# A change to a kernel

A Trainium2 kernel in raw Bass. Each change is traced through the code before it is run; then its result is given, and at the end why.

## The inputs

From the reference program:

~~~python
kernel_name = 'mk_gnn_preln_d2_gnn_r8_2fd842'
~~~

The reference program's inputs, by name, type and shape:

~~~text
x: float32 [6250, 128]
src: int32 [200000]
dst: int32 [200000]
edge_attr_128: float32 [200000, 128]
edge_weight: float32 [200000]
L0_gnn_W: float32 [128, 128]
L0_gnn_a: float32 [1, 256]
L1_gnn_W1: float32 [3, 128, 128]
L1_gnn_b1: float32 [3, 128]
L1_gnn_g_mlp: float32 [3, 128]
L1_gnn_be_mlp: float32 [3, 128]
L1_gnn_W2: float32 [3, 128, 128]
L1_gnn_b2: float32 [3, 128]
L1_gnn_g_out: float32 [3, 128]
L1_gnn_be_out: float32 [3, 128]
~~~

## The kernel

This version passes the check below. Parts that the changes do not touch are left out, as marked.

~~~python
from contextlib import ExitStack
import concourse.bass as bass
from concourse import mybir
ALU = mybir.AluOpType
ACT = mybir.ActivationFunctionType
AX = mybir.AxisListType
# ... lines 7 to 12 stand in the diff
NODES = 6250
EDGES = 200000
LAYERS = 3
BLOCKS = -(-NODES // P)
LAST = NODES - (BLOCKS - 1) * P
COLS = BLOCKS * P
CHUNK = 512
CHUNKS = -(-COLS // CHUNK)
BY_CHUNK = CHUNK // P
TAIL_BLOCKS = 3
SETTLE = 9
PART_LEAD = 2
ELU_AT = 5
TAIL_FROM = BLOCKS - TAIL_BLOCKS
# ... lines 27 to 32 stand in the diff
BY_BANK = CHUNK // ROW
FILLS = -(-BLOCKS // BY_BANK)
# ... lines 35 to 60 left out
G_TILES = 7
G_CHUNKS = BLOCKS // G_TILES
G_HALVES = 2 * G_CHUNKS
BUCKETS = 36
BANK = (0, 1, 2, 3, 4, 0, 1, 5, 2, 3, 0, 1, 4, 5)
HOT = (0, 1, 2, 3, 0, 1, 2)
BANKS, HOTS = max(BANK) + 1, max(HOT) + 1
def since(places):
# ... lines 69 to 77 stand in the diff
WINDOW_AT = 2
LOAD_AT = 6
# ... lines 80 to 82 left out
BY_UNIT = G_CHUNKS
G_UNITS = G_HALVES // BY_UNIT
# ... lines 85 to 87 left out
UNITS = WHOLE_UNITS + 1
# ... lines 89 to 92 left out
U_WINDOW = 64
OTHERS = GROUPS - BUCKETS
FAR_LOADED = 16 * (6 + 1 + REST_U + 2 + T - 1 - TAIL_T)
STEP = 1
# ... lines 97 to 109 left out
def build(nc, x, src, dst, edge_attr, edge_weight, W, a, W1, b1, g_mlp, be_mlp, W2, b2, g_out, be_out, out):
    ctx = ExitStack()
    with ctx:
        def sb(name, shape, dt=F32):
            return ctx.enter_context(nc.sbuf_tensor(name, shape, dt))
        def sem(name):
            return ctx.enter_context(nc.semaphore(name))
        att_rows = nc.dram_tensor("att_rows", (ATT_ROWS, PARTS * ROW), BF16).ap()
# ... lines 118 to 121 left out
        gin_rows = [nc.dram_tensor(f"gin_rows{n}", (NODES, D), F32).ap() for n in range(LAYERS)]
# ... lines 123 to 129 left out
        nodes = sb("nodes", [P, BLOCKS, D])
# ... lines 131 to 140 left out
        ident = sb("ident", [P, P])
# ... lines 142 to 145 left out
        lane_one = sb("lane_one", [P, 1])
# ... lines 147 to 152 left out
        stat = sb("stat", [P, 7, BLOCKS])
        ln = sb("ln", [P, BLOCKS, 6])
        ln_mv = sb("ln_mv", [P, BLOCKS, 2])
# ... lines 156 to 176 left out
        def placed(name, shape, dt, at):
            size = (2 if dt == BF16 else 4)
            for n in shape[1:]:
                size *= n
            end = at + -(-size // 32) * 32
            assert OVER <= at and end <= TOP, (name, at, end)
            return nc.alloc_sbuf_tensor_at(name, shape, dt, offset=at), end
        SORTED_AT = TOP - 42528
        low, at = placed("low", [P, 2, BLOCKS * GROUPS], F32, SORTED_AT)
        abuf, at = placed("abuf", [P, 2, HALF_T, D], F32, at)
        ridx, at = placed("ridx", [P, GROUPS, T], I32, at)
        att, at = placed("att", [P, BLOCKS, ROW], F32, SORTED_AT)
        unit_dst, at = placed("unit_dst", [P, UNITS, U], F32, at)
        far_by_group, at = placed("far_by_group", [P, OTHERS, T], F32, at)
        assert at <= TOP - 6368
        row_part = ridx[:, :, :].bitcast(F32)
        fld, at = placed("fld", [P, FIELDS, GROUPS, T], BF16, OVER)
        iota_b, at = placed("iota_b", [P, BLOCKS, T], BF16, at)
        hi_bf, at = placed("hi_bf", [P, GROUPS, T], BF16, at)
# ... lines 196 to 198 left out
        src_i, at = placed("src_i", [P, GROUPS, T], I32, SORT_AT)
        dst_i, at = placed("dst_i", [P, GROUPS, T], I32, at)
        wgt, at = placed("wgt", [P, GROUPS, T], F32, at)
        part_i, LAST_AT = placed("part_i", [P, GROUPS, T], I32, at)
        last_part, at = placed("last_part", [P, BLOCKS, ROW], BF16, LAST_AT)
        assert at <= SORTED_AT, (at, SORTED_AT, nc.sbuf_base)
        blk_hot = []
        at = SORT_AT
# ... lines 207 to 209 left out
        scan, at = placed("scan", [P, BLOCKS, OH_T], BF16, at)
        keep_mask, at = placed("keep_mask", [P, BLOCKS, OH_T], BF16, at)
        first_hot, at = placed("pos_hot0", [P, T, P], BF16, at)
        assert at <= LAST_AT, (at, LAST_AT)
        second_hot, at = placed("pos_hot1", [P, T, P], BF16, WORK_AT)
        pos_hot = (first_hot, second_hot)
        second_field, at = placed("field1", [P, FIELDS * BLOCKS, T], BF16, at)
        field = (sums[:, COLUMNS:COLUMNS + FIELDS * BLOCKS * T // 2].bitcast(BF16).rearrange("p (f t) -> p f t", t=T), second_field)
        stage, at = placed("stage", [P, 2, P], F32, at)
# ... lines 219 to 223 left out
        turned_hot, at = placed("turned_hot", [P, 2, GROUPS * P], BF16, OVER)
        val, at = placed("val", [P, A_SLOTS, A_TILES, SUM], F32, at)
        src_hot, at = placed("src_hot", [P, A_SLOTS, A_TILES, P], F32, at)
        h_win, at = placed("h_win", [P, GROUPS, PARTS * ROW], BF16, at)
        z, at = placed("z", [P, 3, A_SLOTS, A_TILES], F32, at)
        lx, at = placed("lx", [P, STEP, ROW], F32, at)
        ly, at = placed("ly", [P, STEP, ROW], F32, at)
        lhot, at = placed("lhot", [P, STEP, P], F32, at)
        lidx, at = placed("lidx", [P, 4, STEP], I32, at)
        lsm, at = placed("lsm", [P, 5, STEP], F32, at)
        own, at = placed("own", [P, TAIL_BLOCKS, D], F32, at)
        elu, at = placed("elu", [P, TAIL_BLOCKS, D], F32, at)
        places, at = placed("places", [P, GROUPS + 1], F32, at)
        list_f, at = placed("list_f", [1, GROUPS + 1], F32, at)
# ... lines 238 to 252 stand in the diff
        attr = sums[:, 0:COLS].rearrange("p (b d) -> p b d", d=D)
        left_over = sums[:, 0:COLUMNS].rearrange("p (g t) -> p g t", t=T)
        two_parts = agg0[:, 0:BLOCKS * ROW].bitcast(BF16).rearrange("p (b t c) -> p b t c", t=2, c=ROW)
        low_lo, low_w = low[:, 0, :], low[:, 1, :]
        ps = ctx.enter_context(nc.psum_tensor("ps", [P, 8, CHUNK], F32))
# ... lines 258 to 263 left out
        s_var, s_std, s_scaled = sem("variance_ready"), sem("deviation_ready"), sem("scale_ready")
        s_normed = [sem(f"normed{n}") for n in range(2)]
        s_turned, s_copied = sem("turned"), sem("turned_copied")
        TURNS = {t: k * CHUNKS for k, t in enumerate(["att_in", "gin_in"] + [f"gin_out{n}" for n in range(LAYERS)])}
# ... lines 268 to 279 left out
        s_thot, s_given, s_zl, s_ez, s_e = sem("turned_hot_ready"), sem("rows_given"), sem("leaky_ready"), sem("exp_ready"), sem("e_ready")
        s_shot, s_val, s_added, s_kept = sem("src_hot_ready"), sem("val_ready"), sem("val_summed"), sem("block_kept")
# ... lines 282 to 290 stand in the diff
        s_ug, s_ua = [sem(f"unit_gathered{k}") for k in range(2)], [sem(f"unit_attr_loaded{k}") for k in range(2)]
        s_uraw, s_umsg, s_uhot, s_usum, s_uagg = sem("unit_raw_ready"), sem("unit_message_ready"), sem("unit_hot_ready"), sem("unit_used"), sem("unit_added")
        s_lg = [{t: sem(f"gleft_{t}{n}") for t in ("loaded", "gathered", "raw", "msg", "hot", "win", "added", "done")} for n in range(LAYERS)]
        s_left_added = sem("left_messages_added")
        s_mm, s_mmk, s_mmv = sem("product"), sem("product_kept"), sem("product_kept_by_dve")
        s_bnv, s_bns, s_bnp, s_act = sem("bn_var"), sem("bn_std"), sem("bn_scale"), sem("normed_kept")
        s_out = sem("own_rows_loaded_then_out_stored")
# ... lines 298 to 301 left out
        def rows_of(t, c):
# ... lines 303 to 308 stand in the diff
            return [(b, LAST if b == BLOCKS - 1 else P) for b in range(4 * c, min(4 * c + 4, BLOCKS))]
        def chunks_before(n, m):
            return (2 * n + m) * CHUNKS
        def kept_by_dve(m, c):
            return m == 1 and c % 3 != 1
        def wait_kept(eng, n, m, c):
# ... lines 315 to 317 left out
            eng.wait_ge(s_mmv if by_dve else s_mmk, count)
        PIECES = ((0, 13), (13, 25), (25, 37), (37, BLOCKS))
        LEFT_READY, LAST_READY = (1, 2, 4, 6), (3, 5, 7, 8)
        ALL_ROWS = 16 * (2 * len(PIECES) + 1)
        def left_of(n):
            begin, end = PIECES[n]
# ... lines 324 to 341 left out
        def normed(eng, c):
            if c % 2 == 0:
                eng.wait_ge(s_normed[1], c // 2 + 1)
            else:
                eng.wait_ge(s_normed[0], CHUNKS + c // 2 + 1)
# ... lines 347 to 355 left out
        def of_place(n, g, k, whole, rest):
            p = half_place(k)
            of_layer = whole * len(range(p, UNITS, 2)) + (rest - whole if (UNITS - 1) % 2 == p else 0)
            last = rest if isinstance(g, int) and unit(g, k) == UNITS - 1 else whole
# ... lines 360 to 366 left out
        def window_at(reg):
# ... lines 368 to 379 stand in the diff
            sp.dma_start(nodes[0:LAST, BLOCKS - 1, :], x[whole:NODES]).then_inc(s_nodes, 16)
# ... lines 381 to 419 left out
            rows = att_rows[0:COLS].rearrange("(b p) c -> p b c", p=P)
            sp.dma_start(att_rows[COLS:ATT_ROWS], zeros[:, 0:PARTS * ROW // 2].bitcast(BF16)).then_inc(s_att_row, 16)
            def store_first(n):
                begin, end = PIECES[n]
# ... lines 424 to 466 left out
            def load_left(columns, done, freed):
                most = listed(rounds_i, slice(0, 1), GROUPS + 1)
                with sp.Fori(0, most) as j:
                    g, steps = listed(group_i, bass.ds(j, 1), GROUPS), listed(steps_i, bass.ds(j, 1), STEPS)
                    with sp.Fori(0, steps) as s:
                        sp.wait_ge(freed, STEPS * j + s + 1)
                        with nc.allow_non_contiguous_dma(reason="one edge to a partition"):
                            for to, of in columns:
                                sp.dma_start(to, of[:, bass.ds(g * T + s * STEP, STEP)]).then_inc(done, 16)
            load_left(((lidx[:, 0, :], left_src), (lidx[:, 1, :], left_dst), (lsm[:, 0, :], left_w), (lsm[:, 1, :], left_u)),
# ... lines 477 to 490 stand in the diff
                             slots[at, :, c * G_TILES * D:(c + 1) * G_TILES * D].rearrange("o p e -> (o p) e")).then_inc(s_attr[c], 16)
            def load_unit(n, i, k):
                sp.wait_ge(s_usum, n * UNITS + unit(i, k) - 1 + 2)
                u = unit(i, k)
                if isinstance(i, int) and u == UNITS - 1:
# ... lines 496 to 498 left out
                else:
                    of = edge_attr[UNITS_AT:REST_AT].rearrange("(u p k) d -> u p (k d)", p=P, k=U)
                    of = of[slice(u, u + 1) if isinstance(u, int) else bass.ds(u, 1)]
                    sp.dma_start(unit_attr[:, half_place(k), :, :].rearrange("p k d -> p (k d)"), of.rearrange("o p e -> (o p) e")).then_inc(s_ua[half_place(k)], 16)
            def load_group(n, i):
                for h in range(G_HALVES):
                    if h % 2 == 0:
                        load_chunk(n, i, h // 2)
                    if h % BY_UNIT == LOAD_AT and unit_at(i, h) is not None:
# ... lines 508 to 516 stand in the diff
                load_group(n, BUCKETS - 1)
                load_left(((gidx[:, 0, :], left_src), (gidx[:, 1, :], left_dst), (gidx[:, 2, :], left_eid), (gsm[:, 0, :], left_v)),
# ... lines 519 to 528 stand in the diff
            pool.memset(ident[:, :], 1.0)
            pool.memset(tri[:, :], 1.0).then_inc(s_const, 1)
            pool.wait_ge(s_const, 1)
            pool.affine_select(out=ident[:, :], in_=ident[:, :], compare_op=ALU.is_equal, fill=0.0,
# ... lines 533 to 548 left out
            for k in range(3):
                first = P - 2 * BLOCKS if k == 0 else 0
# ... lines 551 to 571 left out
            def gather_left(gathers, ready, each, done):
                most = listed(rounds_i, slice(0, 1), GROUPS + 1)
                with pool.Fori(0, most) as j:
                    steps = listed(steps_i, bass.ds(j, 1), STEPS)
                    with pool.Fori(0, steps) as s:
                        pool.wait_ge(ready, 16 * each * (STEPS * j + s + 1))
                        pool.sem_inc(s_pool, 1)
                        for k in range(STEP):
                            for to, of, idx in gathers:
                                pool.indirect_dma_start(out=to[:, k, :], out_offset=None, in_=of,
                                                        in_offset=bass.IndirectOffsetOnAxis(ap=idx[:, k:k + 1], axis=0)).then_inc(done, 16)
# ... lines 583 to 587 left out
            pool.wait_ge(s_kept, LEFT_AT + 2)
# ... lines 589 to 600 stand in the diff
                            gather_left(((gx, gin_rows[n], gidx[:, 0, :]), (gy, edge_attr, gidx[:, 2, :])), s_lg[n]["loaded"], 4, s_lg[n]["gathered"])
                        u = unit(i, k)
                        pool.wait_ge(s_uraw, n * UNITS + u - 1 + 2)
                        for t in range(tiles_of(i, k)):
                            half = G_HALVES * i + BY_UNIT * k + t - GATHER_LEAD
                            pool.wait_ge(s_used, G_HALVES * (n * BUCKETS + 1) + half)
                            pool.indirect_dma_start(out=unit_x[:, half_place(k), t, :], out_offset=None, in_=gin_rows[n],
                                                    in_offset=bass.IndirectOffsetOnAxis(ap=unit_src[:, u, t:t + 1], axis=0)).then_inc(s_ug[half_place(k)], 16)
        @block.scalar
        def _(act):
            act.wait_ge(s_w_turned, 1)
            act.activation(W_turned[:, :], ps[:, 7, 0:D], ACT.Copy).then_inc(s_w_kept, 1)
            act.wait_ge(s_w_turned, 2)
            act.activation(W_sb[:, D:ROW], ps[:, 7, 0:2], ACT.Copy).then_inc(s_w_kept, 1)
# ... lines 615 to 737 left out
            for c in range(A_CHUNKS):
                weigh(BLOCKS - 1, c, False)
                if c == ELU_AT:
                    settle(BLOCKS - 1 - LEFT_AT, False)
                    act.dma_start(own[:, :, :], h_rows[TAIL_FROM * P:COLS, 0:D].rearrange("(b p) c -> p b c", p=P)).then_inc(s_out, 16)
            act.wait_ge(s_elu, TAIL_FROM + 2)
            act.activation(elu[:, :, :], sums_of(TAIL_FROM, BLOCKS)[:, :, 0:D], ACT.Exp).then_inc(s_expm, 1)
            act.wait_ge(s_var, 2)
            act.activation(stat[:, 4, :], stat[:, 3, :], ACT.Sqrt).then_inc(s_std, 1)
# ... lines 747 to 753 stand in the diff
                w = width(c)
# ... lines 755 to 781 stand in the diff
                    act.activation(attr[:, first:first + tiles, :], attr[:, first:first + tiles, :], ACT.Relu).then_inc(s_msg, 1)
                def message_of_unit(i, k):
                    tiles = tiles_of(i, k)
                    act.wait_ge(s_uraw, n * UNITS + unit(i, k) + 1 + 2)
                    act.activation(unit_attr[:, half_place(k), 0:tiles, :], unit_attr[:, half_place(k), 0:tiles, :], ACT.Relu).then_inc(s_umsg, 1)
                def left_message():
                    with act.Fori(0, listed(rounds_i, slice(0, 1), GROUPS + 1)) as j:
# ... lines 789 to 807 stand in the diff
                group_of(BUCKETS - 1)
                def keep(m, c):
                    to, w = (flat, agg)[m], width(c)
                    act.wait_ge(s_mm, chunks_before(n, m) + c + 1)
                    act.activation(to[:, c * CHUNK:c * CHUNK + w], ps[:, 4 + c % 4, 0:w], ACT.Identity,
                                   bias=par[:, 3 * m, n:n + 1]).then_inc(s_mmk, 1)
                def normalise(m, c):
                    to, w = (flat, agg)[m], width(c)
# ... lines 816 to 821 stand in the diff
                    act.wait_ge(s_bnv, 2 * n + m + 1)
                    act.activation(bn_t[:, 1:2], bn_t[:, 0:1], ACT.Sqrt).then_inc(s_bns, 1)
                    act.wait_ge(s_bnp, 2 * n + m + 1)
                    for c in range(CHUNKS):
# ... lines 826 to 835 stand in the diff
            def link(ins):
                steps[0] += 1
                ins.then_inc(s_step, 1)
                vec.wait_ge(s_step, steps[0])
            def moments(begin):
                for b in range(begin, BLOCKS):
                    ins = vec.bn_stats(ln[:, b, :], nodes[:, b, :])
# ... lines 843 to 846 left out
                vec.tensor_scalar(stat[:, 3, :], ln_mv[:, :, 1], LN_EPS, None, ALU.add).then_inc(s_var, 1)
            vec.memset(zeros[:, :], 0.0)
            vec.memset(nodes[96:P, BLOCKS - 1, :], 0.0).then_inc(s_pad, 1)
# ... lines 850 to 904 left out
            def leave(n):
                begin, end = PIECES[n]
# ... lines 907 to 910 left out
            def last_of(n):
                begin, end = PIECES[n]
# ... lines 913 to 1006 left out
            def settle(p, c):
# ... lines 1008 to 1010 left out
                rows, total = sums[:, at], sums[:, slice(p * SUM + D, p * SUM + SUM) if isinstance(p, int) else bass.ds(p * SUM + D, 1)]
                node = nodes[:, slice(p, p + 1) if isinstance(p, int) else bass.ds(p, 1), :].rearrange("p o d -> p (o d)")
                done = SETTLE * p
# ... lines 1014 to 1099 left out
            vec.sem_inc(s_la["done"], 1)
            vec.wait_ge(s_list, 1)
            with vec.Fori(0, listed(rounds_i, slice(0, 1), GROUPS + 1)) as j:
                windows = listed(windows_i, bass.ds(j, 1), BLOCKS)
                with vec.Fori(0, listed(steps_i, bass.ds(j, 1), STEPS)) as s:
# ... lines 1105 to 1115 left out
                    with vec.Fori(0, windows) as w:
# ... lines 1117 to 1120 left out
                        part = sums[:, bass.ds(w * SUM, SUM)]
                        vec.tensor_tensor(part, part, ps[:, 7, 0:SUM], ALU.add).then_inc(s_la["added"], 1)
                        vec.wait_ge(s_la["added"], BLOCKS * q + w + 1)
                    vec.sem_inc(s_la["done"], 1)
# ... lines 1125 to 1131 left out
            rows = sums_of(TAIL_FROM, BLOCKS)
# ... lines 1133 to 1147 left out
            link(vec.tensor_tensor(nodes[:, of, :], nodes[:, of, :], elu[:, :, :], ALU.add))
# ... lines 1149 to 1151 left out
            link(vec.reciprocal(stat[:, 5, :], stat[:, 4, :]))
            vec.scalar_tensor_tensor(stat[:, 6, :], ln_mv[:, :, 0], -1.0, stat[:, 5, :], ALU.mult, ALU.mult).then_inc(s_scaled, 1)
            vec.memset(agg[:, NODES:AGG_COLS], 0.0)
# ... lines 1155 to 1164 stand in the diff
            vec.sem_inc(s_agg, 1)
            vec.sem_inc(s_uraw, 2)
            vec.sem_inc(s_uagg, 1)
            vec.sem_inc(s_used, G_HALVES)
# ... lines 1169 to 1187 stand in the diff
                    vec.wait_ge(s_used, halves_before + G_HALVES * g + 2 * c + 2 - 2 * HOT_SINCE[c] + G_HALVES)
                    vec.tensor_tensor(dst_hot[:, HOT[c], :, :], iota_one[:, :].unsqueeze(1).to_broadcast([P, G_TILES, P]),
                                      dl.rearrange("p o b -> p (o b)").unsqueeze(2).to_broadcast([P, G_TILES, P]), ALU.is_equal).then_inc(s_dhot, 1)
                def add_attributes(i, h):
                    first, tiles = half_of(h)
                    if h % 2 == 0:
                        vec.wait_ge(s_attr[h // 2], 16 * (n * BUCKETS + i + 1))
                    vec.wait_ge(s_gath, halves_before + G_HALVES * i + h + 1 + G_HALVES)
                    vec.tensor_tensor(attr[:, first:first + tiles, :], ps[:, BANK[h], 0:tiles * D].rearrange("p (b d) -> p b d", d=D),
                                      attr[:, first:first + tiles, :], ALU.add).then_inc(s_pre, 1)
                def add_window(g):
                    vec.wait_ge(s_used, halves_before + G_HALVES * (g + 1) + G_HALVES)
                    base = vec.value_load(base_i[0:1, slice(g, g + 1) if isinstance(g, int) else bass.ds(g, 1)], min_val=0, max_val=NODES - 1)
                    part = agg[:, bass.ds(window_at(base), WINDOW)]
                    vec.tensor_tensor(part, part, ps[:, 7, 0:WINDOW], ALU.add).then_inc(s_agg, 1)
                def add_unit(i, k):
                    u, tiles = unit(i, k), tiles_of(i, k)
# ... lines 1205 to 1212 left out
                def add_unit_window(i, k):
# ... lines 1214 to 1217 left out
                    part = agg[:, bass.ds(window_at(base), U_WINDOW)]
                    vec.tensor_tensor(part, part, ps[:, 6, 0:U_WINDOW], ALU.add).then_inc(s_uagg, 1)
                def add_left():
                    with vec.Fori(0, listed(rounds_i, slice(0, 1), GROUPS + 1)) as j:
                        windows = listed(windows_i, bass.ds(j, 1), BLOCKS)
                        with vec.Fori(0, listed(steps_i, bass.ds(j, 1), STEPS)) as s:
# ... lines 1224 to 1228 left out
                            with vec.Fori(0, windows) as w:
# ... lines 1230 to 1234 left out
                                part = agg[:, bass.ds(w * P, P)]
                                vec.tensor_tensor(part, part, ps[:, 6, 0:P], ALU.add).then_inc(s_lg[n]["added"], 1)
                                vec.wait_ge(s_lg[n]["added"], BLOCKS * q + w + 1)
                            vec.sem_inc(s_lg[n]["done"], 1)
                    vec.sem_inc(s_left_added, 1)
                def group_of(i, more, first=False):
                    last = isinstance(i, int) and i == BUCKETS - 1
                    for h in range(G_HALVES):
                        c = h // 2
                        if last and h == LAST_LEFT:
                            add_left()
                        if h % 2 == 0:
# ... lines 1247 to 1254 stand in the diff
                                turn_sources(i + 1, c + TURN_LEAD - G_HALVES // 2)
                        k = unit_at(i, h)
                        if h == WINDOW_AT and not first:
                            add_window(i - 1)
                        if h == BY_UNIT + KEEP_AT and unit_at(i, 0) is not None:
                            add_unit_window(i, 0)
                        if h == KEEP_AT and not (isinstance(i, int) and (i == 0 or unit_at(i - 1, BY_UNIT) is None)):
# ... lines 1262 to 1271 stand in the diff
                    group_of(i, True)
                group_of(BUCKETS - 1, False)
                add_window(BUCKETS - 1)
                add_unit_window(BUCKETS - 1, 1)
                def keep(m, c):
                    to, w = (flat, agg)[m], width(c)
                    vec.wait_ge(s_mm, chunks_before(n, m) + c + 1)
                    vec.tensor_scalar(to[:, c * CHUNK:c * CHUNK + w], ps[:, 4 + c % 4, 0:w], par[:, 3 * m, n:n + 1], None,
                                      ALU.add).then_inc(s_mmv, 1)
                for m in range(2):
# ... lines 1282 to 1284 left out
                    for c in range(CHUNKS):
# ... lines 1286 to 1289 left out
                        ins = vec.bn_stats(bn[:, c, :], to[:, c * CHUNK:c * CHUNK + w])
# ... lines 1291 to 1293 left out
                    vec.wait_ge(s_bns, 2 * n + m + 1)
                    link(vec.reciprocal(bn_t[:, 2:3], bn_t[:, 1:2]))
# ... lines 1296 to 1311 stand in the diff
                for c in range(CHUNKS):
                    ready(c)
                    if c >= 2:
                        pe.wait_ge(s_copied, TURNS[name] + c - 1)
                    for b, size in blocks_of(c):
                        ins = of(b, size, ps[:, 6 + c % 2, (b % 4) * P:(b % 4 + 1) * P])
                    ins.then_inc(s_turned, 1)
            pe.wait_ge(s_const, 2)
            pe.wait_ge(s_attw, 32)
            pe.transpose(ps[:, 7, 0:D], W_sb[:, 0:D], ident[:, :]).then_inc(s_w_turned, 1)
# ... lines 1322 to 1326 left out
            for b in range(BLOCKS):
                c = b // BY_BANK
                pe.wait_ge(s_copied, b // BY_CHUNK + 1)
# ... lines 1330 to 1418 left out
            def sum_left(ready, hot_ready, done, product):
                with pe.Fori(0, listed(rounds_i, slice(0, 1), GROUPS + 1)) as j:
                    windows = listed(windows_i, bass.ds(j, 1), BLOCKS)
                    with pe.Fori(0, listed(steps_i, bass.ds(j, 1), STEPS)) as s:
                        q = STEPS * j + s
                        with pe.Fori(0, windows) as w:
                            pe.wait_ge(ready, q + 1)
                            pe.wait_ge(hot_ready, BLOCKS * q + w + 1)
                            for k in range(STEP):
                                ins = product(k)
                            ins.then_inc(done, 1)
            pe.wait_ge(s_list, 1)
            sum_left(s_la["val"], s_la["hot"], s_la["win"],
                     lambda k: pe.matmul(ps[:, 7, 0:SUM], lhot[:, k, :], lx[:, k, 0:SUM], start=(k == 0), stop=(k == STEP - 1)))
# ... lines 1433 to 1439 stand in the diff
            pe.sem_inc(s_usum, 2)
            for n in range(LAYERS):
                pe.wait_ge(s_copied, TURNS["gin_in" if n == 0 else f"gin_out{n - 1}"] + CHUNKS)
                halves_before, units_before = n * BUCKETS * G_HALVES, n * UNITS
                def gather(i, h):
                    first, tiles = half_of(h)
                    if h % 2 == 0:
                        pe.wait_ge(s_sturned, (halves_before + G_HALVES * i + h) // 2 + 1 if isinstance(i, int)
# ... lines 1448 to 1459 stand in the diff
                    c = h // 2
                    pe.wait_ge(s_msg, halves_before + G_HALVES * i + h + 1)
                    if h % 2 == 0:
                        pe.wait_ge(s_dhot, halves_before // 2 + G_HALVES // 2 * i + c + 1)
# ... lines 1464 to 1470 left out
                def sum_unit(i, k):
                    u, tiles = unit(i, k), tiles_of(i, k)
# ... lines 1473 to 1482 left out
                def group_of(i, more):
                    last = isinstance(i, int) and i == BUCKETS - 1
                    for h in range(G_HALVES):
                        if last and h == LAST_LEFT:
                            sum_left_messages()
                        if h + G_LEAD < G_HALVES:
                            gather(i, h + G_LEAD)
                        elif more:
                            gather(i + 1, h + G_LEAD - G_HALVES)
                        sum_half(i, h)
                        if h % BY_UNIT == SUM_AT and unit_at(i, h) is not None:
                            if last and unit_at(i, h) == 1:
                                pe.wait_ge(s_left_added, n + 1)
                            sum_unit(i, unit_at(i, h))
                for h in range(G_LEAD):
                    gather(0, h)
                group_of(0, True)
                group_of(1, True)
                with pe.Fori(2, BUCKETS - 1) as i:
                    group_of(i, True)
# ... lines 1503 to 1509 stand in the diff
                        w = width(c)
                        if m == 1:
                            pe.wait_ge(s_act, chunks_before(n, 0) + c + 1)
                        if c >= 4:
                            wait_kept(pe, n, m, c - 4)
                        pe.matmul(ps[:, 4 + c % 4, 0:w], w_sb[:, n, :], of[:, c * CHUNK:c * CHUNK + w],
                                  start=True, stop=True).then_inc(s_mm, 1)
                turn(f"gin_out{n}", lambda b, size, to: pe.transpose(to[0:size, :], agg[:, b * P:b * P + size], ident[:, :]),
                     lambda c: pe.wait_ge(s_act, chunks_before(n, 1) + c + 1))
_INS = ["x", "src", "dst", "edge_attr_128", "edge_weight", "L0_gnn_W", "L0_gnn_a", "L1_gnn_W1", "L1_gnn_b1",
        "L1_gnn_g_mlp", "L1_gnn_be_mlp", "L1_gnn_W2", "L1_gnn_b2", "L1_gnn_g_out", "L1_gnn_be_out"]
def kernel(**inputs):
    import numpy as _np
# ... lines 1523 to 1535 left out
~~~

## The check

Each version is built for the chip and then run in the instruction-level simulator with its race detector on. The run must end, and the outputs must be finite and agree with the reference within bounds. A version can fail by a data race, a semaphore race, a deadlock, NaN or inf, wrong values, a read of memory that it has not written, or a refusal by the build. The simulator fills memory that was never written with NaN and refuses most reads of bytes that still belong to an earlier tile.

## Change 1, to the kernel above

~~~diff
--- before.py
+++ after.py
@@ -7,6 +7,7 @@
 F32 = mybir.dt.float32
 I32 = mybir.dt.int32
 BF16 = mybir.dt.bfloat16
+F32R = mybir.dt.float32r
 RED = bass.bass_isa.ReduceOp
 P = 128
 D = 128
@@ -27,6 +28,7 @@
 OWN_LOADS = BLOCKS - TAIL_BLOCKS + 1
 WINDOW = 128
 PARTS = 3
+HALVES = 2
 ROW = D + 2
 SUM = D + 1
 S1, S2 = D, D + 1
@@ -69,9 +71,10 @@
     n = len(places)
     return [next(d for d in range(1, n + 1) if places[(k - d) % n] == places[k]) for k in range(n)]
 BANK_SINCE, HOT_SINCE = since(BANK), since(HOT)
+STAGES = 7
 G_LEAD = 3
 FIRST = 4
-TURN_LEAD = 3
+TURN_LEAD = min(HOT_SINCE)
 ADD_AT = 3
 SUM_AT = 4
 KEEP_AT = 0
@@ -238,15 +241,18 @@
         assert at <= SORTED_AT, (at, SORTED_AT, nc.sbuf_base)
         agg, at = placed("agg", [P, AGG_COLS], F32, OVER)
         flat, at = placed("flat", [P, COLS], F32, at)
-        x_parts, end = placed("x_parts", [P, PARTS, BLOCKS, D], BF16, at)
+        x_high, end = placed("x_high", [P, BLOCKS, D], F32R, at - 4 * COLS)
+        x_low, end = placed("x_low", [P, BLOCKS, D], F32R, at)
         dst_hot, at = placed("dst_hot", [P, HOTS, G_TILES, P], F32, end)
-        src_turned, at = placed("src_turned", [P, BLOCKS * P], BF16, at)
+        src_rows, at = placed("src_rows", [P, BLOCKS * P], BF16, at)
+        src_turned, at = placed("src_turned", [P, HOTS, G_TILES * P], F32R, at)
+        x_stage, _ = placed("x_stage", [P, STAGES, CHUNK], F32, at)
         unit_x, at = placed("unit_x", [P, 2, U, D], F32, at)
         unit_attr, at = placed("unit_attr", [P, 2, U, D], F32, at)
         unit_hot, at = placed("unit_hot", [P, 2, U, U_WINDOW], F32, at)
-        ghot, at = placed("ghot", [P, STEP, P], F32, at)
-        gx, at = placed("gx", [P, STEP, D], F32, at)
-        gy, at = placed("gy", [P, STEP, D], F32, at)
+        of_moments, of_stat = ln[:, :, :].rearrange("p b s -> p (b s)"), stat[:, :, :].rearrange("p k b -> p (k b)")
+        gx, gy = (of_moments[:, k * D:(k + STEP) * D].rearrange("p (s d) -> p s d", d=D) for k in range(2))
+        ghot = of_stat[:, 0:STEP * P].rearrange("p (s d) -> p s d", d=P)
         gidx, at = placed("gidx", [P, 3, STEP], I32, at)
         gsm, at = placed("gsm", [P, 2, STEP], F32, at)
         work = sums[:, 0:COLS]
@@ -282,9 +288,9 @@
         s_z = sem("z_ready")
         s_elu, s_expm, s_settled = sem("elu_in_ready"), sem("elu_exp_ready"), sem("block_settled")
         s_la = {t: sem(f"left_{t}") for t in ("loaded", "gathered", "z", "zl", "ez", "e", "val", "hot", "win", "added", "done", "masked")}
-        s_gin_row = sem("gin_rows_stored")
+        s_gin_row = [sem(f"gin_rows_stored{k}") for k in range(2)]
         s_lo, s_attr = s_win[0:G_CHUNKS], [sem(f"slot_attr_loaded{c}") for c in range(G_CHUNKS)]
-        s_part, s_rest, s_last = sem("part_ready"), sem("rest_ready"), sem("last_part_ready")
+        s_high, s_low = sem("high_part_ready"), sem("low_part_ready")
         s_sturned, s_gath, s_pre, s_msg, s_dhot = sem("src_turned_ready"), sem("rows_gathered"), sem("message_summed"), sem("message_ready"), sem("dst_hot_ready")
         s_used, s_agg = sem("message_used"), sem("window_added")
         s_far = sem("units_loaded_then_far_edges_stored")
@@ -303,6 +309,17 @@
             if c == CHUNKS - 1:
                 return t[0:LAST, c * CHUNK:c * CHUNK + D]
             return t[:, c * CHUNK:(c + 1) * CHUNK].rearrange("p (b d) -> p b d", d=D)
+        def staged(c):
+            if c == CHUNKS - 1:
+                return x_stage[0:LAST, c % STAGES, 0:D]
+            return x_stage[:, c % STAGES, :].rearrange("p (b d) -> p b d", d=D)
+        def part_of(t, c):
+            return t[0:LAST, BLOCKS - 1, :] if c == CHUNKS - 1 else t[:, BY_CHUNK * c:BY_CHUNK * (c + 1), :]
+        def rows_stored(n, c):
+            return 16 * (n * len(range(c % 2, CHUNKS, 2)) + c // 2 + 1)
+        def all_stored(eng, n):
+            for c in (CHUNKS - 2, CHUNKS - 1):
+                eng.wait_ge(s_gin_row[c % 2], rows_stored(n, c))
         def width(c):
             return min(CHUNK, NODES - c * CHUNK)
         def blocks_of(c):
@@ -368,12 +385,18 @@
             return nc.s_assert_within(reg, 0, NODES - 1, skip_runtime_bounds_check_because="a window begins at a destination")
         @block.sync
         def _(sp):
-            def store_rows(to, ready, done):
+            def store_rows(n, of, ready):
                 for c in range(CHUNKS):
                     ready(c)
-                    rows = to[c * CHUNK:min((c + 1) * CHUNK, NODES)]
-                    sp.dma_start(rows if c == CHUNKS - 1 else rows.rearrange("(b p) d -> p b d", p=P),
-                                 rows_of(flat, c)).then_inc(done, 16)
+                    if c >= 2:
+                        sp.wait_ge(s_gin_row[c % 2], rows_stored(n, c - 2))
+                    rows = gin_rows[n][c * CHUNK:min((c + 1) * CHUNK, NODES)]
+                    sp.dma_start(rows if c == CHUNKS - 1 else rows.rearrange("(b p) d -> p b d", p=P), of(c)).then_inc(s_gin_row[c % 2], 16)
+            def store_out(ready):
+                for c in range(CHUNKS):
+                    ready(c)
+                    rows = out[c * CHUNK:min((c + 1) * CHUNK, NODES)]
+                    sp.dma_start(rows if c == CHUNKS - 1 else rows.rearrange("(b p) d -> p b d", p=P), rows_of(flat, c)).then_inc(s_out, 16)
             sp.wait_ge(s_pad, 1)
             whole = (BLOCKS - 1) * P
             sp.dma_start(nodes[:, 0:BLOCKS - 1, :], x[0:whole].rearrange("(b p) d -> p b d", p=P)).then_inc(s_nodes, 16)
@@ -477,14 +500,15 @@
                       s_la["loaded"], s_la["done"])
             for k in range(LOADS_THEN, len(loads)):
                 load_half(k)
-            store_rows(gin_rows[0], lambda c: normed(sp, c), s_gin_row)
+            store_rows(0, lambda c: rows_of(work, c), lambda c: normed(sp, c))
             slots = attr_table[0:TRASH].rearrange("(g p b) d -> g p (b d)", p=P, b=BLOCKS)
             sources = rows_by_group.rearrange("g b s -> g (b s)")
             def load_chunk(n, g, c):
                 at = slice(g, g + 1) if isinstance(g, int) else bass.ds(g, 1)
                 done = n * BUCKETS + g
-                sp.wait_ge(s_gath, G_HALVES * done + 2 * c + 2 - G_HALVES + G_HALVES)
-                sp.dma_start(src_turned[:, c * G_TILES * P:(c + 1) * G_TILES * P],
+                if not isinstance(g, int) or done > 0:
+                    sp.wait_ge(s_sturned, G_CHUNKS * done + c + 1 - G_CHUNKS)
+                sp.dma_start(src_rows[:, c * G_TILES * P:(c + 1) * G_TILES * P],
                              sources[at, c * G_TILES * P:(c + 1) * G_TILES * P].rearrange("o e -> (o e)").partition_broadcast(P)).then_inc(s_lo[c], 16)
                 sp.wait_ge(s_used, G_HALVES * done + 2 * c + 2 - G_HALVES + G_HALVES)
                 sp.dma_start(attr[:, c * G_TILES:(c + 1) * G_TILES, :].rearrange("p b d -> p (b d)"),
@@ -508,9 +532,14 @@
                         load_unit(n, i, unit_at(i, h))
             for k in range(2):
                 sp.wait_ge(s_scat[k], scattered(len(loads) - 1 - (len(loads) - 1 - k) % 2))
-            sp.wait_ge(s_var, 2)
+            sp.wait_ge(s_turned, TURNS["gin_in"] + CHUNKS)
+            sp.wait_ge(s_low, CHUNKS)
+            all_stored(sp, 0)
             load_group(0, 0)
             for n in range(LAYERS):
+                if n > 0:
+                    sp.wait_ge(s_low, CHUNKS * (n + 1))
+                    all_stored(sp, n)
                 load_group(n, 1)
                 with sp.Fori(2, BUCKETS - 1) as i:
                     load_group(n, i)
@@ -519,10 +548,9 @@
                           s_lg[n]["loaded"], s_lg[n]["done"])
                 if n + 1 < LAYERS:
                     load_group(n + 1, 0)
-                to, done = (gin_rows[n + 1], s_gin_row) if n + 1 < LAYERS else (out, s_out)
-                store_rows(to, lambda c: sp.wait_ge(s_copied, TURNS[f"gin_out{n}"] + c + 1), done)
-            for n in range(LAYERS):
-                sp.wait_ge(s_gin_row, 16 * CHUNKS * (n + 1))
+                    store_rows(n + 1, staged, lambda c: sp.wait_ge(s_copied, TURNS[f"gin_out{n}"] + c + 1))
+                else:
+                    store_out(lambda c: sp.wait_ge(s_copied, TURNS[f"gin_out{n}"] + c + 1))
             sp.wait_ge(s_out, 16 * (CHUNKS + OWN_LOADS))
         @block.gpsimd
         def _(pool):
@@ -589,12 +617,8 @@
             for k in range(LOADS_THEN, len(loads)):
                 scatter_half(k)
             for n in range(LAYERS):
-                for c in range(G_CHUNKS):
-                    of = slice(c * G_TILES, (c + 1) * G_TILES)
-                    pool.wait_ge(s_part, 2 * (G_CHUNKS * n + c) + 2)
-                    pool.tensor_tensor(x_parts[:, 2, of, :], unit_x[:, c % 2, :, :], x_parts[:, 1, of, :], ALU.subtract).then_inc(s_last, 1)
-                pool.wait_ge(s_last, G_CHUNKS * (n + 1))
-                pool.wait_ge(s_gin_row, 16 * CHUNKS * (n + 1))
+                pool.wait_ge(s_low, CHUNKS * (n + 1))
+                all_stored(pool, n)
                 for i in range(BUCKETS):
                     for k in [unit_at(i, h) for h in range(0, G_HALVES, BY_UNIT) if unit_at(i, h) is not None]:
                         if i == BUCKETS - 1 and k == 1:
@@ -747,7 +771,7 @@
             act.wait_ge(s_scaled, 1)
             for c in range(0, CHUNKS, 2):
                 for b, _ in blocks_of(c):
-                    ins = act.activation(flat[:, b * D:(b + 1) * D], nodes[:, b, :], ACT.Relu, bias=stat[:, 6, b:b + 1], scale=stat[:, 5, b:b + 1])
+                    ins = act.activation(work[:, b * D:(b + 1) * D], nodes[:, b, :], ACT.Relu, bias=stat[:, 6, b:b + 1], scale=stat[:, 5, b:b + 1])
                 ins.then_inc(s_normed[1], 1)
             def keep_columns(c):
                 act.wait_ge(s_turned, TURNS["gin_in"] + c + 1)
@@ -755,27 +779,12 @@
                 act.activation(agg[:, c * CHUNK:c * CHUNK + w], ps[:, 6 + c % 2, 0:w], ACT.Copy).then_inc(s_copied, 1)
             act.wait_ge(s_small, 128)
             for n in range(LAYERS):
-                rows = flat[:, :].rearrange("p (b d) -> p b d", d=D)
-                def first_part(c):
-                    of = slice(c * G_TILES, (c + 1) * G_TILES)
-                    last = min((c + 1) * G_TILES - 1, BLOCKS - 1) // BY_CHUNK
-                    if n == 0:
-                        for t in (last - 1, last):
-                            normed(act, t)
-                    else:
-                        act.wait_ge(s_copied, TURNS[f"gin_out{n - 1}"] + last + 1)
-                    act.activation(x_parts[:, 0, of, :], rows[:, of, :], ACT.Copy).then_inc(s_part, 1)
-                def second_part(c):
-                    of = slice(c * G_TILES, (c + 1) * G_TILES)
-                    act.wait_ge(s_rest, G_CHUNKS * n + c + 1)
-                    act.activation(x_parts[:, 1, of, :], unit_x[:, c % 2, :, :], ACT.Copy).then_inc(s_part, 1)
-                first_part(0)
-                for c in range(PART_LEAD):
-                    if n == 0:
-                        for t in range(c * CHUNKS // PART_LEAD, (c + 1) * CHUNKS // PART_LEAD):
-                            keep_columns(t)
-                    second_part(c)
-                    first_part(c + 1)
+                if n == 0:
+                    for c in range(CHUNKS):
+                        normed(act, c)
+                        of = slice(BY_CHUNK * c, min(BY_CHUNK * (c + 1), BLOCKS))
+                        act.activation(x_high[:, of, :], work.rearrange("p (b d) -> p b d", d=D)[:, of, :], ACT.Copy).then_inc(s_high, 1)
+                        keep_columns(c)
                 def message(i, h):
                     first, tiles = half_of(h)
                     act.wait_ge(s_pre, G_HALVES * n * BUCKETS + G_HALVES * i + h + 1 + BANKS)
@@ -789,19 +798,14 @@
                         with act.Fori(0, listed(steps_i, bass.ds(j, 1), STEPS)) as s:
                             act.wait_ge(s_lg[n]["raw"], STEPS * j + s + 1)
                             act.activation(gx[:, :, :], gx[:, :, :], ACT.Relu).then_inc(s_lg[n]["msg"], 1)
-                def group_of(i, parts=False):
+                def group_of(i):
                     for h in range(G_HALVES):
                         if isinstance(i, int) and i == BUCKETS - 1 and h == LAST_LEFT:
                             left_message()
                         message(i, h)
-                        c = h // 2 + PART_LEAD
-                        if parts and h % 2 == 1 and c < G_CHUNKS:
-                            second_part(c)
-                            if c + 1 < G_CHUNKS:
-                                first_part(c + 1)
                         if h % BY_UNIT == ADD_AT and unit_at(i, h) is not None:
                             message_of_unit(i, unit_at(i, h))
-                group_of(0, True)
+                group_of(0)
                 group_of(1)
                 with act.Fori(2, BUCKETS - 1) as i:
                     group_of(i)
@@ -816,6 +820,12 @@
                     act.activation(to[:, c * CHUNK:c * CHUNK + w], to[:, c * CHUNK:c * CHUNK + w],
                                    ACT.Identity if m == 1 and n == LAYERS - 1 else ACT.Relu,
                                    bias=bn_t[:, 5:6], scale=bn_t[:, 3:4]).then_inc(s_act, 1)
+                def high_part(c):
+                    act.wait_ge(s_copied, TURNS[f"gin_out{n}"] + c + 1)
+                    if c == CHUNKS - 1:
+                        act.activation(x_high[:, BLOCKS - 1, :], x_stage[:, c % STAGES, 0:D], ACT.Copy).then_inc(s_high, 1)
+                    else:
+                        act.activation(part_of(x_high, c), staged(c), ACT.Copy).then_inc(s_high, 1)
                 for c in range(CHUNKS):
                     keep(0, c)
                 for m in range(2):
@@ -826,10 +836,15 @@
                         normalise(m, c)
                         if m == 0 and c >= 2 and not kept_by_dve(1, c - 2):
                             keep(1, c - 2)
+                        if m == 1 and c >= 2 and n + 1 < LAYERS:
+                            high_part(c - 2)
                     if m == 0:
                         for c in range(CHUNKS - 2, CHUNKS):
                             if not kept_by_dve(1, c):
                                 keep(1, c)
+                    elif n + 1 < LAYERS:
+                        for c in range(CHUNKS - 2, CHUNKS):
+                            high_part(c)
         @block.vector
         def _(vec):
             steps = [0]
@@ -1155,10 +1170,10 @@
             for c in range(1, CHUNKS, 2):
                 last = min((c + 1) * BY_CHUNK, BLOCKS)
                 for b in range(c * BY_CHUNK, last):
-                    ins = vec.tensor_scalar(flat[:, b * D:(b + 1) * D], nodes[:, b, :], ln_mv[:, b, 0:1], stat[:, 5, b:b + 1],
+                    ins = vec.tensor_scalar(work[:, b * D:(b + 1) * D], nodes[:, b, :], ln_mv[:, b, 0:1], stat[:, 5, b:b + 1],
                                             ALU.subtract, ALU.mult)
                 link(ins)
-                rows = flat[:, c * CHUNK:last * D]
+                rows = work[:, c * CHUNK:last * D]
                 vec.tensor_scalar(rows, rows, 0.0, None, ALU.max).then_inc(s_normed[0], 1)
             vec.wait_ge(s_small, 128)
             vec.sem_inc(s_pre, BANKS)
@@ -1169,19 +1184,17 @@
             for k in range(2):
                 vec.wait_ge(s_scat[k], scattered(len(loads) - 1 - (len(loads) - 1 - k) % 2))
             for n in range(LAYERS):
-                rows = flat[:, :].rearrange("p (b d) -> p b d", d=D)
                 halves_before, units_before = n * BUCKETS * G_HALVES, n * UNITS
                 vec.sem_inc(s_lg[n]["done"], 1)
-                def rest(c):
-                    of = slice(c * G_TILES, (c + 1) * G_TILES)
-                    vec.wait_ge(s_part, 2 * G_CHUNKS * n + (1 if c == 0 else 2 * c + 1))
-                    if c >= 2:
-                        vec.wait_ge(s_last, G_CHUNKS * n + c - 1)
-                    vec.tensor_tensor(unit_x[:, c % 2, :, :], rows[:, of, :], x_parts[:, 0, of, :], ALU.subtract).then_inc(s_rest, 1)
+                def low_part(c):
+                    vec.wait_ge(s_high, c + 1)
+                    of = slice(BY_CHUNK * c, min(BY_CHUNK * (c + 1), BLOCKS))
+                    vec.tensor_tensor(x_low[:, of, :], work.rearrange("p (b d) -> p b d", d=D)[:, of, :], x_high[:, of, :], ALU.subtract).then_inc(s_low, 1)
                 def turn_sources(i, c):
-                    of = src_turned[:, c * G_TILES * P:(c + 1) * G_TILES * P]
                     vec.wait_ge(s_lo[c], 16 * (n * BUCKETS + i + 1 + A_TILES))
-                    vec.tensor_scalar(of, of, lane_one[:, 0:1], None, ALU.is_equal).then_inc(s_sturned, 1)
+                    vec.wait_ge(s_gath, halves_before + G_HALVES * i + 2 * c + 2 - 2 * HOT_SINCE[c] + G_HALVES)
+                    vec.tensor_scalar(src_turned[:, HOT[c], :], src_rows[:, c * G_TILES * P:(c + 1) * G_TILES * P], lane_one[:, 0:1], None,
+                                      ALU.is_equal).then_inc(s_sturned, 1)
                 def point_targets(g, c):
                     dl = dl_slot[:, :].rearrange("p (b g) -> p g b", g=BUCKETS)
                     dl = dl[:, g:g + 1, c * G_TILES:(c + 1) * G_TILES] if isinstance(g, int) else dl[:, bass.ds(g, 1), c * G_TILES:(c + 1) * G_TILES]
@@ -1247,8 +1260,6 @@
                             point_targets(i, c)
                         add_attributes(i, h)
                         if h % 2 == 1:
-                            if first and c + PART_LEAD < G_CHUNKS:
-                                rest(c + PART_LEAD)
                             if c + TURN_LEAD < G_HALVES // 2:
                                 turn_sources(i, c + TURN_LEAD)
                             elif more:
@@ -1262,10 +1273,11 @@
                             add_unit_window(i - 1, 1)
                         if h % BY_UNIT == ADD_AT and k is not None:
                             add_unit(i, k)
-                rest(0)
+                if n == 0:
+                    for c in range(CHUNKS):
+                        low_part(c)
                 for c in range(TURN_LEAD):
                     turn_sources(0, c)
-                rest(1)
                 group_of(0, True, first=True)
                 group_of(1, True)
                 with vec.Fori(2, BUCKETS - 1) as i:
@@ -1296,16 +1308,27 @@
                     link(vec.tensor_tensor(bn_t[:, 3:4], bn_t[:, 2:3], par[:, 3 * m + 1, n:n + 1], ALU.mult))
                     link(vec.tensor_tensor(bn_t[:, 4:5], bn_mv[:, 0:1], bn_t[:, 3:4], ALU.mult))
                     vec.tensor_tensor(bn_t[:, 5:6], par[:, 3 * m + 2, n:n + 1], bn_t[:, 4:5], ALU.subtract).then_inc(s_bnp, 1)
+                def low_of_staged(c):
+                    vec.wait_ge(s_high, CHUNKS * (n + 1) + c + 1)
+                    vec.wait_ge(s_copied, TURNS[f"gin_out{n}"] + c + 1)
+                    vec.tensor_tensor(part_of(x_low, c), staged(c), part_of(x_high, c), ALU.subtract).then_inc(s_low, 1)
                 name = f"gin_out{n}"
                 for c in range(CHUNKS):
                     vec.wait_ge(s_turned, TURNS[name] + c + 1)
                     of = ps[0:LAST, 6 + c % 2, 0:D] if c == CHUNKS - 1 else ps[:, 6 + c % 2, :].rearrange("p (b d) -> p b d", d=D)
                     if n == LAYERS - 1:
                         at = nodes[0:LAST, BLOCKS - 1, :] if c == CHUNKS - 1 else nodes[:, BY_CHUNK * c:BY_CHUNK * (c + 1), :]
-                        ins = vec.tensor_tensor(rows_of(flat, c), of, at, ALU.add)
+                        vec.tensor_tensor(rows_of(flat, c), of, at, ALU.add).then_inc(s_copied, 1)
                     else:
-                        ins = vec.tensor_copy(rows_of(flat, c), of)
-                    ins.then_inc(s_copied, 1)
+                        if c >= STAGES:
+                            vec.wait_ge(s_gin_row[(c - STAGES) % 2], rows_stored(n + 1, c - STAGES))
+                        if c == CHUNKS - 1:
+                            link(vec.memset(x_stage[96:P, c % STAGES, 0:D], 0.0))
+                        vec.tensor_copy(staged(c), of).then_inc(s_copied, 1)
+                        if c >= 1:
+                            low_of_staged(c - 1)
+                if n + 1 < LAYERS:
+                    low_of_staged(CHUNKS - 1)
         @block.tensor
         def _(pe):
             def turn(name, of, ready):
@@ -1433,7 +1456,7 @@
             with pe.Fori(LEFT_AT, BLOCKS - 1) as b:
                 block_of(b, True)
             block_of(BLOCKS - 1, False)
-            turn("gin_in", lambda b, size, to: pe.transpose(to[:, 0:P], flat[:, b * D:(b + 1) * D], ident[:, :]),
+            turn("gin_in", lambda b, size, to: pe.transpose(to[:, 0:P], work[:, b * D:(b + 1) * D], ident[:, :]),
                  lambda c: normed(pe, c))
             pe.wait_ge(s_small, 128)
             pe.sem_inc(s_gath, G_HALVES)
@@ -1448,12 +1471,12 @@
                                    else halves_before // 2 + G_HALVES // 2 * i + h // 2 + 1)
                     pe.wait_ge(s_pre, halves_before + G_HALVES * i + h + 1 - BANK_SINCE[h] + BANKS)
                     if isinstance(i, int) and i == 0 and h < G_HALVES:
-                        pe.wait_ge(s_last, G_CHUNKS * n + h // 2 + 1)
+                        pe.wait_ge(s_low, CHUNKS * n + (first + tiles - 1) // BY_CHUNK + 1)
                     for k in range(tiles):
                         b = first + k
-                        for part in range(PARTS):
-                            ins = pe.matmul(ps[:, BANK[h], k * D:(k + 1) * D], src_turned[:, b * P:(b + 1) * P], x_parts[:, part, b, :],
-                                            start=(k == 0 and part == 0), stop=(k == tiles - 1 and part == PARTS - 1))
+                        hot = src_turned[:, HOT[h // 2], b % G_TILES * P:(b % G_TILES + 1) * P]
+                        pe.matmul(ps[:, BANK[h], k * D:(k + 1) * D], hot, x_high[:, b, :], start=(k == 0), stop=False)
+                        ins = pe.matmul(ps[:, BANK[h], k * D:(k + 1) * D], hot, x_low[:, b, :], start=False, stop=(k == tiles - 1))
                     ins.then_inc(s_gath, 1)
                 def sum_half(i, h):
                     first, tiles = half_of(h)
@@ -1503,7 +1526,6 @@
                 group_of(BUCKETS - 1, False)
                 pe.wait_ge(s_agg, (n + 1) * BUCKETS + 1)
                 pe.wait_ge(s_uagg, (n + 1) * UNITS + 1)
-                pe.wait_ge(s_gin_row, 16 * CHUNKS * (n + 1))
                 for m in range(2):
                     of, w_sb = (agg, W1_sb) if m == 0 else (flat, W2_sb)
                     for c in range(CHUNKS):
~~~

### Trace

1. Hunks in diff order:
- Constants: `F32R`, `HALVES`, `STAGES = 7`, `TURN_LEAD = min(HOT_SINCE)`.
- Layout: `x_parts` becomes `x_high` (on `flat`'s bytes) and `x_low`. `src_turned` is split into `src_rows` and a four-slot F32R ring. `x_stage` starts where `unit_x` starts. `gx`, `gy` move onto `ln`, and `ghot` onto `stat`.
- Semaphores: two `s_gin_row`, plus `s_high` and `s_low`. `s_part`, `s_rest` and `s_last` go.
- Helpers: `staged`, `part_of`, `rows_stored`, `all_stored`.
- SP: new row stores, new waits in `load_chunk` and before groups 0 and 1.
- Pool: last-part work removed, two waits changed.
- ACT: normalises into `work`, makes `x_high`.
- DVE: normalises into `work`, makes `x_low`, turns sources into the ring, copies through `x_stage`.
- PE: transposes `work`, two F32R matmuls per tile, the `s_gin_row` wait before the MLP removed.

2. Constants: BLOCKS 49, LAST 106, COLS 6272, CHUNKS 13, G_CHUNKS 7. For HOT (0,1,2,3,0,1,2), HOT_SINCE is (3,3,3,7,4,4,4), so TURN_LEAD stays 3.

3. Layout bytes: `flat` takes 25088, a multiple of 32, so `at - 4 * COLS` is exactly its start and `x_low` follows it. The old `unit_x[:, c % 2, :, :]` matched seven tiles, so U is 7. `unit_x` plus `unit_attr` is 7168 + 7168 = 14336, and `x_stage` is 7·512·4 = 14336, an exact cover. Net growth: −37632 + 25088 + 14336 − 1536 = +256 bytes. OVER and TOP are not printed, so the total cannot be formed.

4. Does the source ring overwrite a slot still being read? `turn_sources(0, 4)` waits for `s_gath` 10 − 8 + 14 = 16, which is chunk 0's two halves after the 14 preset. It is called after `add_attributes(0, 3)`, which needs 18, so it cannot block. For group i+1, chunk 0 is turned after half 9 of group i; the threshold is 14i + 14 + 2 − 6 + 14 = 14i + 24, ten halves, exactly those already awaited. Chunk 2 at half 13 needs all fourteen. At a layer start the thresholds are 10, 12, 14 above `halves_before`, all met. PE uses `HOT[h // 2]` and `b % G_TILES`; 49 = 7·7 keeps them aligned.

5. `src_rows` has one copy. SP waits for `s_sturned` 7·done + c − 6, the previous group's turn of that chunk; DVE turns in that order. Group 0 of layer 0 skips the wait since nothing was turned. For group 1, chunk 0 the count is 1, reached before DVE needs the new load. No cycle forms with the `s_used` wait, which names the previous group's halves.

6. `work` and `attr` are both `sums[:, 0:COLS]`. Can the attribute load of group 0 hit unread rows? Their readers are the PE transpose, the ACT copy, the DVE subtraction and the DMA to `gin_rows[0]`. SP waits for `s_turned` gin_in + 13, for `s_low` 13 (each after its `s_high`), and `all_stored(sp, 0)`. Each reader is covered. The old contents of `sums` were read by the tail before `s_scaled`.

7. Row-store counts: even chunks are 7, odd 6. `all_stored` for n = 1 waits for 16·12 odd and 16·14 even. `sp.wait_ge(s_gin_row[c % 2], rows_stored(n, c - 2))` leaves one DMA per semaphore in flight, which satisfies the Trainium skill's DMA page on two transfers sharing a count.

8. `x_stage` reuse: chunk 7 takes slot 0. DVE waits for `rows_stored(n + 1, 0)`, and its own `low_of_staged(0)` earlier waited for ACT's `s_high`. DMA and ACT readers are therefore finished. Chunk 12 takes slot 5 and waits for chunk 5. The memset covers partitions 96 to 127, `link` waits for it, then rows 0 to 105 are copied. ACT's 128-row read of the last block thus sees only written bytes. `x_low` rows 106 to 127 keep finite layer-0 values, and no source selects them.

9. Does staging circle? ACT normalises chunk c, then waits for the copy of c − 2. PE transposed c − 2 after its `s_act`; DVE copies c, then waits for high part c − 1. ACT reaches that after normalising c + 1, which needs no DVE progress. SP issues `load_group(n + 1, 0)` before the stores; its waits name turned and used counts of the finished layer. No cycle appears.

10. Does that early `load_group(n + 1, 0)` put a unit into `unit_attr` beneath `x_stage`? It would only if `unit_at(0, h)` is not None, and that function is left out. The printed test `unit_at(i - 1, BY_UNIT) is None` guarded by an integer i allows for an integer group without a unit, and the new `s_low` and `all_stored` waits stand before `load_group(n, 1)`. The lines do not establish a collision. For later units those waits cover DVE, ACT and DMA readers, and Pool has the same two before `unit_x` gathers. This stays the open risk.

11. `x_high` on `flat`: gathers finish on PE before the MLP products, so `keep(0, c)` is ordered by `s_mm`. Writes of the new high part follow `s_bnp` for m = 1, which needs statistics of every m = 1 product and so every `flat` read. The removed PE wait protected a DMA from `flat`; the only such DMA left is the final output. DVE writes it after the transposes.

12. `gx` spans columns 0 to 127 of `ln`'s 294, `gy` 128 to 255; `ghot` takes 128 of `stat`'s 343. `s_low` 13 follows all normalisation, the last use of `stat`. `ln` was consumed before `s_var`. Pool waits for `s_low`, so these are free.

13. Matmul: both operands are F32R, output fp32 in PSUM. `start` falls only on k = 0 of a bank, so later columns find cleared bits, as the PSUM page of the Trainium skill describes, and the low part accumulates. The `s_low` threshold at half 13 is (48 // 4) + 1 = 13 and at half 0 is 1. F32R is produced by ACT and DVE writes, never by a cast of bits. High plus low restores more than one part; how far the write rounds is not stated by the Trainium skill, though any residue is small.

14. `act` and DVE writes before the scatter finishes: `x_high` sits where `flat` was already written at that time; `x_low` comes after DVE's `s_scat` waits, `src_rows` after SP's.

15. No certain fault was found. The riskiest access is the staging buffer over the unit buffers, closed for later groups by `sp.wait_ge(s_low, CHUNKS * (n + 1))` with `all_stored(sp, n)`; group 0 rests on unprinted lines, as does the 256-byte growth. The forecast is a pass.

Verdict before the run: it passes the check (chance of passing: 73 in 100).

### Result

The version passed the check.

## Why change 1 passed

A near version failed with a data race:

~~~text
PsumBankConflict: PSUM bank conflict (core 0): Activation READ(ps) and the earlier DVE READ(ps) both use PSUM bank 6, partitions 0-31, and nothing orders them: the earlier instruction is DVE instruction #5060 and engine Activation is only synchronized with DVE instructions through #5059.
Prior Instruction I-19388 : DVE TensorCopy wait:S[turned]>=27 out=[dt.float32@x_stage_97_set:[[3584, 128], [1, 512]]] in=[dt.float32@ps_set+3072:[[4096, 128], [1, 512]]]  update:S[turned_copied]++1
[cut]
~~~

From that version to this one (the hunks that bear on the fault; 3 others are left out):

~~~diff
--- before.py
+++ after.py
@@ -822,7 +822,9 @@
                                    bias=bn_t[:, 5:6], scale=bn_t[:, 3:4]).then_inc(s_act, 1)
                 def high_part(c):
-                    act.wait_ge(s_turned, TURNS[f"gin_out{n}"] + c + 1)
-                    of = ps[0:LAST, 6 + c % 2, 0:D] if c == CHUNKS - 1 else ps[:, 6 + c % 2, :].rearrange("p (b d) -> p b d", d=D)
-                    act.activation(part_of(x_high, c), of, ACT.Copy).then_inc(s_high, 1)
+                    act.wait_ge(s_copied, TURNS[f"gin_out{n}"] + c + 1)
+                    if c == CHUNKS - 1:
+                        act.activation(x_high[:, BLOCKS - 1, :], x_stage[:, c % STAGES, 0:D], ACT.Copy).then_inc(s_high, 1)
+                    else:
+                        act.activation(part_of(x_high, c), staged(c), ACT.Copy).then_inc(s_high, 1)
                 for c in range(CHUNKS):
                     keep(0, c)
~~~

The place where it could most easily break is `high_part(c)`: both ACT and DVE need the transposed rows of one chunk. Here only DVE reads the PSUM bank, through `vec.tensor_copy(staged(c), of).then_inc(s_copied, 1)`. ACT waits on `TURNS[f"gin_out{n}"] + c + 1` of `s_copied` and then reads `x_stage` in SBUF.

In the near version ACT waited on `s_turned` and read `ps[:, 6 + c % 2, :]` itself. The DVE copy waits on the same semaphore, so one increment released both readers. The message fits: `wait:S[turned]>=27` is 2·13 + 0 + 1, layer 0's chunk 0, and `ps_set+3072` is 6·512, bank 6. ACT was synchronized with DVE only through #5059, and the copy is #5060.

The deciding rule stands in the message and in the Trainium skill's PSUM page: two engines may not access one bank and quadrant at once, two reads included. On a chip that page reports a collision error and mostly wrong read data. The near version on a chip: not run.

Reuse of the stage holds too. Chunk 7 overwrites slot 0 only after `rows_stored(n + 1, 0)`, and `low_of_staged(0)` has by then waited for ACT's read.

The trace in hindsight. The forecast was right. Steps 8 and 9 carry it: they follow `s_copied`, `s_high` and `s_gin_row` around the stage and find neither an overwrite nor a cycle. 

The gap is that no step asks which engines read banks 6 and 7 during `gin_out`. Step 9 states ACT's wait for the copy but does not name the bank conflict, and step 15 ranks the unit buffers as riskiest instead.

Step 10 rests on `unit_at`, left out, and step 3's total on OVER and TOP. The end of step 6 and the `ln` claim in step 12 also lean on lines left out. The pass settles, for the build and simulator only, that the space fits and that no race arises there.

To carry over. When a change gives a PSUM result a second consumer on another engine, check that the two reads of that bank are ordered, or that the second reads an SBUF copy after the copy's own semaphore. A shared wait on the producer does not order two readers.
